# A change to a kernel

A Trainium2 kernel in raw Bass. Each change is traced through the code before it is run; then its result is given, and at the end why.

## The inputs

The reference program's inputs, by name, type and shape:

~~~text
x: float32 [2, 1024, 256]
ctx_1024: float32 [2, 77, 256]
mask_1x1xSxS2_ik0: int32 [1, 1, 1024, 77]
L0_xattn_Wq: float32 [256, 256]
L0_xattn_bq: float32 [256]
L0_xattn_Wk: float32 [256, 256]
L0_xattn_bk: float32 [256]
L0_xattn_Wv: float32 [256, 256]
L0_xattn_bv: float32 [256]
L0_xattn_Wo: float32 [256, 256]
L0_xattn_bo: float32 [256]
L0_ffn_norm_g: float32 [256]
L0_ffn_norm_b: float32 [256]
L0_ffn_slot_g: float32 [256]
L0_ffn_slot_b: float32 [256]
L0_ffn_scale: float32 [1]
L0_ffn_slot_embeds: float32 [16, 64, 256]
L0_ffn_Wg: float32 [16, 256, 512]
L0_ffn_bg: float32 [16, 512]
L0_ffn_Wu: float32 [16, 256, 512]
L0_ffn_bu: float32 [16, 512]
L0_ffn_Wd: float32 [16, 512, 256]
L0_ffn_bd: float32 [16, 256]
L1_xattn_Wq: float32 [256, 256]
L1_xattn_bq: float32 [256]
L1_xattn_Wkv: float32 [256, 512]
L1_xattn_bkv: float32 [512]
L1_xattn_Wproj: float32 [256, 256]
L1_xattn_bproj: float32 [256]
L1_ffn_P_w: float32 [64, 256]
L1_ffn_U1: float32 [12, 64]
L1_ffn_U2: float32 [12, 64]
L1_ffn_U3: float32 [12, 64]
L1_ffn_W1: float32 [12, 1024, 256]
L1_ffn_W2: float32 [12, 256, 1024]
L1_ffn_b2: float32 [12, 256]
~~~

## The kernel

This version passes the check below. Parts that the changes do not touch are left out, as marked.

~~~python
from collections import namedtuple
from contextlib import ExitStack, contextmanager
import concourse.bass as bass
from concourse import mybir
ALU = mybir.AluOpType
ACT = mybir.ActivationFunctionType
AX = mybir.AxisListType
F32 = mybir.dt.float32
BF16 = mybir.dt.bfloat16
F16 = mybir.dt.float16
I32 = mybir.dt.int32
U32 = mybir.dt.uint32
P = 128
B = 2
N = 1024
D = 256
KD = D // P
NT = N // P
S2 = 77
H = 16
DK = D // H
HC = H // KD
HG = 4
NG = H // HG
RT = P // NG
HR = RT // DK
BANK = 512
FLAT = H * S2
NCH = -(-FLAT // P)
CHR = [min(P, FLAT - c * P) for c in range(NCH)]
VH = 3
VC = DK + 1
H0 = [min(c * P // S2, H - VH) for c in range(NCH)]
VCH = B * VH * VC
CPB = BANK // VCH
VPARTS = [(P, 0, CPB), (P, CPB, NCH - 1), (CHR[-1], NCH - 1, NCH)]
EPS = 1e-5
PTG = [range(0, 2), range(2, 6), range(6, NCH)]
E0, SL, F0 = 16, 64, 512
NS = E0 * SL
CS = NS // P
KF = F0 // P
E1, HID = 12, 1024
TOP = 3
LT = (B * N * TOP + E1 * (P - 1)) // P
LTE = LT + LT % 2
R = 3
DA = 64
KH = HID // P
HH = HID // 2
KQ = KH // 2
RING = 4
AR = 4
GR = 3
QUAD = 4
# ... lines 56 to 61 stand in the diff
WH = E1 * KD * HH
ROUTER = D + R * E1
SCALE = 0.25
NEG = -1.0e9
BIG = 3.0e38
Turn = namedtuple("Turn", "kind tile seat use free half")
def wait(eng, sem, value):
    if isinstance(value, int) and value <= 0:
        return
    eng.wait_ge(sem, value)
def turn_over(pe, place, rows, n=1):
    for _ in range(n):
        pe.matmul(place, rows[:, 0:P], rows[:, 0:BANK], start=True, stop=True)
def before(j, s, n, slots=2):
    return (j, s - n) if s >= n else (j - 1, s - n + slots)
def after(j, s, n, slots=2):
    return (j, s + n) if s + n < slots else (j + 1, s + n - slots)
def tile_steps(eng, turns, step, slots=2):
    for s in range(slots):
        step(0, s, s >= 1, True, True)
    with eng.Fori(1, turns - 1) as j:
        for s in range(slots):
            step(j, s, True, True, True)
    for s in range(slots):
        step(turns - 1, s, True, s < slots - 1, s < slots - 2)
class Chain:
    def __init__(self, eng, sem, per_turn):
        self.eng, self.sem, self.per_turn = eng, sem, per_turn
    def turn(self, i):
        self.base, self.n = i * self.per_turn, 0
    def step(self, ins, hold=True):
        ins.then_inc(self.sem, 1)
        self.n += 1
        if hold:
            self.eng.wait_ge(self.sem, self.base + self.n)
    def hold(self):
        self.eng.wait_ge(self.sem, self.base + self.n)
    def end(self):
        assert self.n == self.per_turn, (self.n, self.per_turn)
def build(nc, t, out):
    xn_d = nc.dram_tensor("xn_d", (B * N, D), F32, kind="Internal").ap()
    p1_rows = [nc.dram_tensor(f"p1_d{c}", (LT * P, HH), F32, kind="Internal").ap() for c in range(2)]
    p1_d = [a.rearrange("(i p) h -> i p h", p=P) for a in p1_rows]
    h_rows = nc.dram_tensor("h_d", (B * N, HID), F32, kind="Internal").ap()
    h_half = h_rows.rearrange("r (c h) -> (r c) h", c=2)
    h_d = h_rows.rearrange("(i p) (c h) -> c i p h", p=P, c=2)
    p2_rows = nc.dram_tensor("p2_d", (B * N * TOP + LT * P, D), F32, kind="Internal").ap()
    p2_d = p2_rows[0:B * N * TOP, :].rearrange("(i p k) d -> i p k d", k=TOP, p=P)
    out_tiles = out.rearrange("b (t p) d -> (b t) p d", p=P)
    ctx = ExitStack()
    def sb(stack, name, shape, dt=F32):
        return stack.enter_context(nc.sbuf_tensor(name, shape, dt))
    def ps(stack, name, shape):
        return stack.enter_context(nc.psum_tensor(name, shape, F32))
    scopes = [(ctx, [])]
    def sem(name):
        stack, names = scopes[-1]
        names.append(stack.enter_context(nc.semaphore(name)))
        return names[-1]
    stale = []
    @contextmanager
    def stage():
        scopes.append((ExitStack(), []))
# ... lines 125 to 132 left out
    with ctx:
# ... lines 134 to 140 left out
        shared = sb(ctx, "shared", [P, QUAD * HH + TT * EP])
# ... lines 142 to 291 left out
        def slot_embeddings():
# ... lines 293 to 319 left out
            def normalise(act, c):
                act.wait_ge(se_power, 2)
                act.activation(SE[:, c, :], SE[:, c, :], ACT.Identity, bias=se_shift[:, c:c + 1], scale=se_rstd[:, c:c + 1])
            return statistics, factors, normalise
        def attention(a, layer, masked, first=False, prefetch=None):
            _, Wk, Wv, Wq, Wo, bkc, bqc, bvr = att[layer]
            st = ExitStack()
            with st:
                bob = sb(st, a + "bob", [P, D])
                if first:
# ... lines 330 to 358 left out
                if first:
# ... lines 360 to 419 left out
                if first:
# ... lines 421 to 443 left out
                if first:
                    shift_ready = sem(a + "shift_ready")
                if first:
# ... lines 447 to 450 left out
                next_begin, next_end, next_power, _ = norm_factors("n0_" if first else "n1_", TT, twice=first,
                                                                part=slice(0, NT - 1))
                with nc.Block() as block:
                    if not first:
# ... lines 455 to 469 left out
                    def _(dve):
# ... lines 471 to 520 left out
                        def step(j, s, v, w, n, a):
                            u = B * j + s
                            softmax_in(j, s, u)
                            if not first and isinstance(j, int) and u == 1:
                                end(dve)
                            if first and isinstance(j, int) and u == 2:
# ... lines 527 to 529 left out
                            if a and not first:
# ... lines 531 to 534 left out
                            if first and isinstance(j, int) and u == 0:
# ... lines 536 to 541 left out
                            if first and isinstance(j, int) and 2 <= u < 2 * B:
# ... lines 543 to 547 left out
                        if not first:
# ... lines 549 to 568 left out
                    def _(pool):
                        if first:
# ... lines 571 to 583 left out
                        def add_bias(j0, j1):
                            with pool.Fori(j0, j1) as j:
                                for s in range(B):
                                    pool.wait_ge(xn_ready, B * j + s + 1)
                                    if first:
# ... lines 589 to 591 left out
                        if first:
# ... lines 593 to 596 left out
                    def _(act):
# ... lines 598 to 602 left out
                        def queries(j, s, u):
                            act.wait_ge(q_mm, u + 1)
                            wait(act, s_mm, NG * (u - 1))
                            for m in range(KD):
                                ins = act.activation(qT[:, s, m, :], psA[:, 1, m * P:(m + 1) * P], ACT.Identity,
                                                     bias=bqc[:, m:m + 1])
# ... lines 609 to 631 left out
                        def step(j, s, v, w, n, a):
# ... lines 633 to 642 left out
                            if not first and v:
                                exponent(j, s, u)
                            if first and isinstance(j, int) and u == 2 * B - 1:
                                act.wait_ge(shift_ready, 4)
                            if first and a:
                                norm_in(*after(j, s, 2), u + 2)
                            if first and isinstance(j, int) and j == NT - 1 and s == 0:
# ... lines 650 to 653 left out
                            if first or not v:
                                exponent(j, s, u)
                        def norm_in(j, s, u):
                            i = s * NT + j
                            wait(act, xT_mm, u - 1)
                            act.activation(xn[:, s], X[:, s, j], ACT.Identity, bias=shift[:, bass.ds(i, 1)],
# ... lines 660 to 662 left out
                        if first:
# ... lines 664 to 672 left out
                        if first:
# ... lines 674 to 676 left out
                    def _(pe):
# ... lines 678 to 732 left out
                        def project(j, s, u, ev):
                            if first and isinstance(j, int) and u == 0:
# ... lines 735 to 740 left out
                        def fill(n=1):
                            turn_over(pe, psO[:, :], shared if first else sel[0:S2], n)
                        def step(j, s, v, w, n, a):
                            u = B * j + s
                            if isinstance(j, int) and u == 1 and not first:
# ... lines 746 to 753 left out
                            if first and isinstance(j, int) and u == 1:
# ... lines 755 to 767 left out
                            if first and isinstance(j, int) and u == 0:
# ... lines 769 to 791 left out
        def soft_mixture():
            st = ExitStack()
            with st:
# ... lines 795 to 813 left out
                with pre:
# ... lines 815 to 823 left out
                    psT = ps(pre, "m_psT", [P, 2, BANK])
# ... lines 825 to 828 left out
                    quads = [[psC[:, 0:BANK], psC[:, BANK:NS], psT[:, 0, :], psT[:, 1, :]],
# ... lines 830 to 860 left out
                    with nc.Block() as block:
# ... lines 862 to 963 left out
                        def _(pe):
                            def input_T(n):
# ... lines 966 to 968 left out
                                for k in range(KD):
                                    mm = pe.transpose(psT[:, n % 2, k * P:(k + 1) * P], XL[:, b, j, k * P:(k + 1) * P],
# ... lines 971 to 1053 left out
                        def _(act):
                            def input_T(n):
                                act.wait_ge(xlT_mm, n + 1)
                                wait(act, l_mm, n - 1)
                                for k in range(KD):
                                    act.activation(xT[:, n % 2, k, :], psT[:, n % 2, k * P:(k + 1) * P], ACT.Identity,
                                                   bias=gains[:, 1, k:k + 1], scale=gains[:, 0, k:k + 1]
# ... lines 1061 to 1071 left out
                            def slots_T(b, h):
                                act.wait_ge(sl_mm, 2 * b + h + 1)
                                act.activation(slT[:, 0, b, h * BANK:(h + 1) * BANK], slot_banks[0][h], ACT.Identity,
                                               bias=gains[:, 1, 0:1], scale=gains[:, 0, 0:1]).then_inc(slT_ready, 1)
                            act.wait_ge(se_mm, 1)
                            act.activation(seT[:, 0, :], psL[:, 0, :], ACT.Identity, bias=sgains[:, 1, 0:1],
# ... lines 1078 to 1100 left out
                with post:
# ... lines 1102 to 1130 left out
                    psY = psE
                    _, Wk, Wv, _, _, bkc, _, bvr = att[1]
                    with nc.Block() as block:
# ... lines 1134 to 1151 left out
                        def _(pe):
# ... lines 1153 to 1180 left out
                            def outputs(j, s, u):
                                pe.wait_ge(ecT_ready, u + 1)
                                wait(pe, cy_done, u - 1)
                                for c in range(CS):
                                    mm = pe.matmul(psY[:, s, 0:D], ecT[:, s, c, :], eos[:, s, c, :],
# ... lines 1186 to 1209 left out
                        def _(dve):
# ... lines 1211 to 1252 left out
                            def residual(j, s, u):
# ... lines 1254 to 1258 left out
                                dve.scalar_tensor_tensor(X[:, s, j], psY[:, s, 0:D], rdc[:, s:s + 1], X[:, s, j],
# ... lines 1260 to 1294 left out
                        def _(act):
# ... lines 1296 to 1298 left out
                            def exponent(j, s, u):
                                wait(act, ec_mm, u - 1)
                                wait(act, cy_step, u - 1)
                                act.activation(ec[:, s, :], L[:, s, j, :], ACT.Exp, bias=nmax[:, s, bass.ds(j, 1)],
# ... lines 1303 to 1322 left out
        def top3_mixture(W, W1, W2, Pw, U, w_ld, w1_ld, w2_ld, load_w1_part, finite):
# ... lines 1324 to 1326 left out
            with st:
# ... lines 1328 to 1353 left out
                first = sb(st, "f_first", [P, TT])
# ... lines 1355 to 1373 left out
                def pick(dve, one, r, h, lo, hi):
                    n = hi - lo
                    z, eq, least = Z[:, r, lo:hi], tmp[:, 0, lo:hi], first[:, lo:hi]
# ... lines 1377 to 1423 left out
                        start[:, 1:E1 + 1].unsqueeze(1).to_broadcast([P, LT, E1]), ALU.is_ge))
                    one.step(dve.tensor_reduce(own[:, :], past[:, :, :], AX.X, ALU.add))
                    one.step(dve.tensor_scalar(own[:, :], own[:, :], float(E1 - 1), None, ALU.min))
                    one.step(dve.tensor_copy(owner[:, r, :], own[0:1, :]))
                def match_tile(dve, i, at_used):
                    wait(dve, at_used, i - AR + 1)
                    return dve.tensor_tensor(
                        at_hit[:, i % AR], iota[:, 0:LTE].unsqueeze(1).to_broadcast([P, TOP, LTE]),
                        pdiv[:, :, i:i + 1].to_broadcast([P, TOP, LTE]), ALU.is_equal)
                def match_two(dve, i, table, numbers, digit, at_used):
                    n = table.shape[-1]
                    wait(dve, at_used, i + 1 - AR + 1)
                    return dve.tensor_tensor(
                        table[:, i % AR:i % AR + 2], numbers[:, 0:n].unsqueeze(1).unsqueeze(1).to_broadcast([P, 2, TOP, n]),
                        digit[:, :, i:i + 2].rearrange("p k t -> p t k").unsqueeze(3).to_broadcast([P, 2, TOP, n]),
                        ALU.is_equal)
                def match_row(dve, i):
                    return dve.tensor_tensor(
                        at_row[:, i % AR], iota[:, :].unsqueeze(1).to_broadcast([P, TOP, P]),
                        pmod[:, :, i:i + 1].to_broadcast([P, TOP, P]), ALU.is_equal)
                def add_tokens(pe, i, digits, found, at_used):
                    for k in range(TOP):
                        mm = pe.matmul(found[:, 0:digits * LTE], at_row[:, i % AR, k, :], at_tile[:, i % AR, k, 0:digits, :],
                                       start=i == 0 and k == 0, stop=i == TT - 1 and k == TOP - 1)
                    mm.then_inc(at_used, 1)
                def found_tokens(dve, one, r, found):
                    one.step(dve.tensor_scalar(pair[:, :], found[:, 0:LT], -1.0, 0.0, ALU.add, ALU.max))
                    one.step(dve.tensor_copy(pairi[:, 0], pair[:, :]))
                    one.step(dve.tensor_copy(toks[:, r, :], pairi[:, 0]))
                    if r == 1:
                        one.step(dve.scalar_tensor_tensor(own[:, :], found[:, 0:LT], 0.0, spare[:, :],
                                                          ALU.is_equal, ALU.mult))
                        one.step(dve.scalar_tensor_tensor(pair[:, :], pair[:, :], float(TOP), found[:, LTE:LTE + LT],
                                                          ALU.mult, ALU.add))
                        one.step(dve.tensor_tensor(pair[:, :], pair[:, :], own[:, :], ALU.add))
                        one.step(dve.tensor_copy(pairi[:, 0], pair[:, :]))
                        one.step(dve.tensor_copy(dest[:, :], pairi[:, 0]))
                        for c in range(2):
                            one.step(dve.tensor_copy(pair[:, :], toks[:, 1, :]))
                            one.step(dve.tensor_scalar(pair[:, :], pair[:, :], 2.0, float(c), ALU.mult, ALU.add))
                            one.step(dve.tensor_copy(pairi[:, 0], pair[:, :]))
                            one.step(dve.tensor_copy(half_toks[:, c, :], pairi[:, 0]))
                spent = att[1][0][:, :, :, :].rearrange("p w k d -> p (w k d)")
                xh = spent[:, 2 * HH:2 * HH + QUAD * D]
                xg = xh.rearrange("p (s d) -> p s d", s=QUAD)
                xg_ld = [sem(f"f_xg_ld{i}") for i in range(QUAD)]
                xgT_mm = sem("f1_xT_mm")
                def fetch(pool, place, source, index, done):
                    pool.indirect_dma_start(place, None, source, bass.IndirectOffsetOnAxis(ap=index, axis=0)
                                            ).then_inc(done, 16)
                def tokens(pool, i):
                    wait(pool, xgT_mm, i - QUAD + 1)
                    fetch(pool, xg[:, i % QUAD, :], xn_d, toks[:, 0, i:i + 1], xg_ld[i % QUAD])
                SUMS = 2 * TT
                FIRST = LT - WHOLE
                def turns_of_products():
                    order = [("first", i) for i in range(FIRST)]
                    for i in range(FIRST):
                        order.append(("second", i))
                        if (i + 1) * WHOLE // FIRST > i * WHOLE // FIRST:
                            order.append(("whole", FIRST + (i + 1) * WHOLE // FIRST - 1))
                    turns, used, freed, half = [], [0] * DEEP, [0] * DEEP, 0
                    for kind, i in order:
# ... lines 1487 to 1493 stand in the diff
                        for k, a in enumerate(seats):
                            freed[a] = half + n
                        turns.append(Turn(kind, i, seats[0], used[seats[0]], free, half))
                        half += n
                    assert sorted(u.tile for u in turns if u.kind != "second") == list(range(LT))
                    assert half == 2 * LT
                    return turns
                turns = turns_of_products()
                halves_of = [(n, c) for n, u in enumerate(turns) for c in ((0, 1) if u.kind == "whole" else (int(u.kind == "second"),))]
                TILES = len(halves_of)
                def landed(n, slot, ring):
                    return 16 * len([i for i in range(n) if i % ring == slot])
                main = ExitStack()
                with main:
                    xTk = sb(main, "f_xTk", [P, LT, KD, P])
                    y_part = xTk[:, :, :, :].rearrange("p i k n -> p i (k n)")
                    xn = y_part[:, LT - TT:LT, :]
                    xT = y_part[:, LT - TT - 2 * KD:LT - TT, :].rearrange("p i n -> p (i n)").rearrange(
                        "p (q s k n) -> p q s k n", q=2, s=2, k=KD)
                    PU = carve(KD * R * E1).rearrange("p (k n) -> p k n", k=KD)
                    ring = shared[:, 0:QUAD * HH].rearrange("p (s h) -> p s h", s=QUAD)
                    po = ring
                    hg = [shared[:, i * HH:(i + 1) * HH] for i in range(QUAD + 1)] + \
                         [sel[:, i * HH:(i + 1) * HH] for i in range(DEEP - QUAD - 1)]
                    hs = spent[:, 0:2 * HH].rearrange("p (s h) -> p s h", s=2)
                    hT = xh.rearrange("p (s k n) -> p s k n", s=2, k=KQ)
                    last = W[:, 0:TT * TOP * D].rearrange("p (i k d) -> p i k d", k=TOP, d=D)
                    diag = y_part[:, 0:TT // 2 * TOP // 2, :].rearrange("p i (h n) -> p (i h) n", n=P)
                    g = [a[:, 0:GR * TOP * HH].rearrange("p (s k h) -> p s k h", s=GR, k=TOP) for a in late]
                    den = sb(main, "f_den", [P, R, TT])
                    b2 = sb(main, "f_b2", [P, D])
                    dwT = shared[:, QUAD * HH:QUAD * HH + TT * EP].rearrange("p (q n) -> p q n", n=P)
                    psT = ps(main, "f1_psT", [P, 2, BANK])
                    psH = ps(main, "f1_psH", [P, 2, HH])
# ... lines 1528 to 1534 stand in the diff
                    consts = sem("f_consts")
                    xn_ready = sem("f_xn_ready")
                    xn_stored = sem("f_xn_stored")
                    pu_mm = sem("f_pu_mm")
                    pu_ready = sem("f_pu_ready")
                    xT_mm = sem("f_xT_mm")
                    r_xT_ready = sem("f_xT_ready")
                    z_mm = sem("f_z_mm")
                    z_copied = sem("f_z_copied")
                    r_step = sem("f_r_step")
                    r_chosen_ready = sem("f_chosen_ready")
                    r_count_mm = sem("f_count_mm")
                    hit_ready = sem("f_hit_ready")
                    tile_ready = sem("f_tile_ready")
                    row_ready = sem("f_row_ready")
                    list0_ready = sem("f_list0_ready")
                    r_at_used = sem("f_at_used")
                    r1_step = sem("f1_r_step")
                    gap_ready = sem("f1_gap_ready")
                    exp_ready = sem("f1_exp_ready")
                    chosen_ready = sem("f2_chosen_ready")
                    count_mm = sem("f2_count_mm")
                    hit_done = sem("f2_hit_done")
                    match_ready = sem("f2_match_ready")
                    owner_ready = sem("f2_owner_ready")
                    at_used = sem("f2_at_used")
                    list_ready = sem("f2_list_ready")
                    b2_clear = sem("f_b2_clear")
                    b2_ld = sem("f_b2_ld")
                    dwb_ready = sem("f_dwb_ready")
                    dwT_mm = sem("f_dwT_mm")
                    dwT_ready = sem("f_dwT_ready")
                    b_mm = sem("f_b_mm")
                    b_done = sem("f_b_done")
                    xT_ready = sem("f1_xT_ready")
                    h_mm = sem("f1_h_mm")
                    po_ready = sem("f_po_ready")
                    po_stored = [sem(f"f_po_stored{i}") for i in range(QUAD)]
                    g_ld = [sem(f"f_g_ld{i}") for i in range(GR)]
                    s_step = sem("f_s_step")
                    hs_ready = sem("f_hs_ready")
                    hs_stored = [sem(f"f_hs_stored{i}") for i in range(2)]
                    hg_ld = [sem(f"f_hg_ld{i}") for i in range(DEEP)]
                    hT_mm = sem("f_hT_mm")
                    hT_ready = sem("f_hT_ready")
                    y_mm = sem("f_y_mm")
                    ya_ready = sem("f_ya_ready")
                    yo_ready = sem("f_yo_ready")
                    yo_stored = sem("f_yo_stored")
                    yo_stored_diag = sem("f_yo_stored_diag")
                    diag_ready = sem("f_diag_ready")
                    last_ld = [sem(f"f_last_ld{i}") for i in range(TT // 2)]
                    last_mm = sem("f_last_mm")
                    o_step = sem("f_o_step")
                    o_ready = sem("f_o_ready")
                    stored = sem("f_stored")
                    COUNT_AT, EXP_AT, DWT_AT, MATCH_AT, TAIL_AT, SPACE, DIAG_AT, AHEAD, W2_STEP = 6, 10, 24, 26, 46, 3, 26, 5, 4
                    DIAGS = TT // 2 * TOP // 2
                    def route_sync(sp):
                        sp.dma_start(iota[:, :], t["c_iota"].partition_broadcast(P)).then_inc(ld, 16)
                        sp.dma_start(below, t["c_below"]).then_inc(ld, 16)
                        sp.dma_start(tokid[:, :], t["c_tokid"]).then_inc(ld, 16)
                        sp.dma_start(spare[:, :], t["c_spare"]).then_inc(ld, 16)
# ... lines 1598 to 1642 left out
                    def route_scalar(act):
                        def inputs_T(q):
                            act.wait_ge(xT_mm, q + 1)
                            wait(act, z_mm, q - 1)
                            act.activation(xT[:, q % 2].rearrange("p s k n -> p (s k n)"), psT[:, q % 2, :], ACT.Copy
# ... lines 1648 to 1663 left out
                    def route_gpsimd(pool):
                        power(pool)
                        pool.memset(ones_b[:, :], 1.0).then_inc(consts, 1)
                        pool.wait_ge(ld, 16 * 4)
                        pool.tensor_copy(below_b[:, :], below).then_inc(consts, 1)
                        pool.memset(b2[:, :], 0.0).then_inc(b2_clear, 1)
                        pool.wait_ge(list0_ready, 1)
                        pool.wait_ge(xn_stored, 16)
                        for i in range(QUAD):
                            tokens(pool, i)
                    def route_tensor(pe):
                        def inputs_T(q):
                            pe.wait_ge(xn_ready, 2 * q + 2)
                            wait(pe, r_xT_ready, q - 1)
                            for s in range(2):
                                for k in range(KD):
                                    mm = pe.transpose(psT[:, q % 2, (KD * s + k) * P:(KD * s + k + 1) * P],
                                                      xn[:, 2 * q + s, k * P:(k + 1) * P], ident[:, :])
                            mm.then_inc(xT_mm, 1)
                        def scores(q):
                            pe.wait_ge(r_xT_ready, q + 1)
                            for s in range(2):
                                b, j = divmod(2 * q + s, NT)
                                for k in range(KD):
                                    mm = pe.matmul(psZ[:, b, j * R * E1:(j + 1) * R * E1], xT[:, q % 2, s, k, :], PU[:, k, :],
                                                   start=k == 0, stop=k == KD - 1)
                            mm.then_inc(z_mm, 1)
                        turn_over(pe, psN, sel[0:S2])
                        inputs_T(0)
                        pe.wait_ge(w_ld, 32)
                        for k in range(KD):
                            mm = pe.matmul(psP[:, k * R * E1:(k + 1) * R * E1], Pw[:, k * P:(k + 1) * P], U[:, :], start=True, stop=True)
                        mm.then_inc(pu_mm, 1)
                        inputs_T(1)
                        turn_over(pe, psN, sel[0:S2])
                        pe.wait_ge(pu_ready, 1)
                        for q in range(TT // 2):
                            scores(q)
                            if q + 2 < TT // 2:
                                inputs_T(q + 2)
                        pe.wait_ge(consts, 2)
                        for b in range(B):
                            mm = count(pe, psN, r_chosen_ready, b * NT, (b + 1) * NT)
                        mm.then_inc(r_count_mm, 1)
                        for i in range(TT):
                            pe.wait_ge(row_ready, i + 1)
                            pe.wait_ge(tile_ready, i + 1)
                            add_tokens(pe, i, 1, psF, r_at_used)
                    with nc.Block() as block:
                        @block.gpsimd
                        def _(pool):
                            route_gpsimd(pool)
                            def all_products(c):
                                for s in range(QUAD):
                                    pool.wait_ge(po_stored[s], landed((c + 1) * LT, s, QUAD))
                            def three(u, k):
                                c, i = divmod(u, TT)
                                if k == 0:
                                    wait(pool, hs_ready, u - GR + 1)
                                fetch(pool, g[u // TT][:, u % GR, k, :], p1_rows[c], rows[:, k, i:i + 1], g_ld[u % GR])
                            def all_sums(c):
                                for s in range(2):
                                    pool.wait_ge(hs_stored[s], landed((c + 1) * TT, s, 2))
# ... lines 1727 to 1733 stand in the diff
                                else:
                                    c = int(u.kind == "second")
                                    fetch(pool, hg[u.seat], h_half, half_toks[:, c, u.tile:u.tile + 1], hg_ld[u.seat])
                            def scatter(n):
                                i = turns[n].tile
                                pool.wait_ge(yo_ready, n - FIRST + 1)
                                pool.indirect_dma_start(p2_rows, bass.IndirectOffsetOnAxis(ap=dest[:, i:i + 1], axis=0),
                                                        y_part[:, i, :], None
                                                        ).then_inc(yo_stored_diag if i < DIAGS else yo_stored, 16)
                            for i in range(QUAD, LT):
                                tokens(pool, i)
                            pool.wait_ge(list_ready, 1)
                            all_products(0)
                            for u in range(TT):
                                if u >= GR:
# ... lines 1749 to 1757 stand in the diff
                                three(TT + r // TOP, r % TOP)
                                while (done - QUAD) * TT * TOP < (r + 1) * spread_over:
                                    hidden(done)
                                    done += 1
                            for n in range(done, FIRST):
                                hidden(n)
                            all_sums(1)
                            for n in range(FIRST, len(turns)):
                                hidden(n)
                                if n >= FIRST + DEEP - 1:
                                    scatter(n - DEEP + 1)
                            for n in range(len(turns) - DEEP + 1, len(turns)):
                                scatter(n)
                        @block.tensor
                        def _(pe):
                            route_tensor(pe)
                            pe.wait_ge(list0_ready, 1)
                            pe.wait_ge(w1_ld[0], 16 * E1)
                            turn_over(pe, psN, W, 3)
                            def turn_tokens(i):
                                pe.wait_ge(xg_ld[i % QUAD], 16 * (i // QUAD + 1))
                                wait(pe, xT_ready, i - 1)
                                for k in range(KD):
                                    mm = pe.transpose(psT[:, i % 2, k * P:(k + 1) * P],
                                                      xg[:, i % QUAD, k * P:(k + 1) * P], ident[:, :])
                                mm.then_inc(xgT_mm, 1)
                            def expand(n):
                                c, i = divmod(n, LT)
                                e = pe.value_load(owner[0:1, 0, i:i + 1], min_val=0, max_val=E1 - 1)
                                if c == 1:
                                    pe.wait_ge(w1_ld[1], e * 16 + 16)
                                pe.wait_ge(xT_ready, i + 1)
                                wait(pe, po_ready, n - 1)
                                for k in range(KD):
                                    mm = pe.matmul(psH[:, n % 2, :], xTk[:, i, k, :], W1[c][:, e, k, :],
                                                   start=k == 0, stop=k == KD - 1)
                                mm.then_inc(h_mm, 1)
                            def turn_weights():
                                pe.wait_ge(dwb_ready, 1)
                                for q in range(TT * EP // P):
                                    mm = pe.transpose(psD[:, q * P:(q + 1) * P],
                                                      dwb[:, q * P // EP:(q + 1) * P // EP, :].rearrange("p t e -> p (t e)"),
                                                      ident[:, :])
                                mm.then_inc(dwT_mm, 1)
                            def bias(i):
                                q, r = divmod(i, P // EP)
                                pe.wait_ge(dwT_ready, 1)
                                pe.wait_ge(b2_ld, 16 * (P // EP))
                                wait(pe, b_done, i - 3)
                                pe.matmul(bias_banks[i % 4], dwT[r * EP:(r + 1) * EP, q, :], b2[r * EP:(r + 1) * EP, :],
                                          start=True, stop=True).then_inc(b_mm, 1)
                            def turn_hidden(m):
                                n, c = halves_of[m]
                                u = turns[n]
                                pe.wait_ge(hg_ld[u.seat], 16 * u.use)
                                wait(pe, hT_ready, m - 1)
                                for k in range(KQ):
                                    mm = pe.transpose(psV[:, m % 2, k * P:(k + 1) * P],
                                                      hg[u.seat + m - u.half][:, k * P:(k + 1) * P], ident[:, :])
                                mm.then_inc(hT_mm, 1)
                            def contract(m):
                                n, c = halves_of[m]
                                u = turns[n]
                                whole = u.kind == "whole"
                                e = pe.value_load(owner[0:1, 1, u.tile:u.tile + 1], min_val=0, max_val=E1 - 1)
# ... lines 1823 to 1829 stand in the diff
                                for k in range(KQ):
                                    mm = pe.matmul(psY[:, n % 2, 0:D], hT[:, m % 2, k, :], W2[c][:, e, k, :],
                                                   start=k == 0 and not (whole and c == 1),
                                                   stop=k == KQ - 1 and not (whole and c == 0))
                                mm.then_inc(y_mm, 1)
                            pe.wait_ge(w1_ld[0], 16 * E1)
                            turn_tokens(0)
                            pe.wait_ge(owner_ready, 1)
                            for i in range(LT):
                                if i + 1 < LT:
                                    turn_tokens(i + 1)
                                expand(i)
                                if i == COUNT_AT:
                                    count(pe, psN, chosen_ready, 0, TT).then_inc(count_mm, 1)
                                if i == DWT_AT:
                                    turn_weights()
                                j = i - MATCH_AT
                                if 0 <= j < TT:
                                    pe.wait_ge(match_ready, j + 1)
                                    add_tokens(pe, j, 2, psF, at_used)
# ... lines 1850 to 1862 stand in the diff
                                pe.wait_ge(last_ld[i % (TT // 2)], 16 * (i // (TT // 2) + 1))
                                wait(pe, o_ready, 2 * (n - 3))
                                for k in range(TOP):
                                    mm = pe.matmul(sum_banks[n % 4][:, 0:D], diag[:, n * TOP + k, :], last[:, i, k, :],
                                                   start=k == 0, stop=k == TOP - 1)
                                mm.then_inc(last_mm, 1)
                        @block.scalar
                        def _(act):
                            route_scalar(act)
                            def tokens_T(i):
                                act.wait_ge(xgT_mm, i + 1)
                                act.activation(xTk[:, i].rearrange("p k n -> p (k n)"), psT[:, i % 2, 0:KD * P],
                                               ACT.Copy).then_inc(xT_ready, 1)
                            def products(n):
                                act.wait_ge(h_mm, n + 1)
                                wait(act, po_stored[n % QUAD], 16 * (n // QUAD))
                                act.activation(po[:, n % QUAD, :], psH[:, n % 2, :], ACT.Copy).then_inc(po_ready, 1)
                            def hidden_T(m):
                                act.wait_ge(hT_mm, m + 1)
                                wait(act, y_mm, m - 1)
                                act.activation(hT[:, m % 2].rearrange("p k n -> p (k n)"), psV[:, m % 2, :], ACT.Gelu
                                               ).then_inc(hT_ready, 1)
                            def first_part(i):
                                act.activation(y_part[:, i, :], psY[:, i % 2, 0:D], ACT.Copy).then_inc(ya_ready, 1)
                            tokens_T(0)
                            for i in range(LT):
                                if i + 1 < LT:
                                    tokens_T(i + 1)
                                products(i)
                                if i == EXP_AT:
                                    act.wait_ge(gap_ready, 1)
                                    flat = wt[:, :, :, :].rearrange("p r k t -> p (r k t)")
                                    act.activation(flat, flat, ACT.Exp).then_inc(exp_ready, 1)
                                if i == DWT_AT:
                                    act.wait_ge(dwT_mm, 1)
                                    act.activation(dwT[:, :, :].rearrange("p q n -> p (q n)"), psD[:, 0:TT * EP], ACT.Copy
                                                   ).then_inc(dwT_ready, 1)
                            for i in range(LT):
                                products(LT + i)
                            hidden_T(0)
                            for m in range(TILES):
                                if m + 1 < TILES:
                                    hidden_T(m + 1)
                                if m < FIRST:
                                    act.wait_ge(y_mm, m + 1)
                                    first_part(m)
                                d = m - FIRST - DIAG_AT
                                if 0 <= d < TT // 2 * TOP:
                                    i, k = 2 * (d // TOP) + 1, d % TOP
                                    act.wait_ge(yo_stored_diag, 16 * DIAGS)
                                    act.activation(diag[:, d, :], ident[:, :], ACT.Copy, scale=wt[:, 1, k, i:i + 1]
                                                   ).then_inc(diag_ready, 1)
                            for i in range(TT):
                                act.wait_ge(o_ready, i + 1)
                                act.dma_start(out_tiles[i], Xf[:, i, :]).then_inc(stored, 16)
                            act.wait_ge(stored, 16 * TT)
                        @block.vector
                        def _(dve):
                            route_vector(dve)
                            one = Chain(dve, r1_step, 0)
                            one.turn(0)
                            owners(dve, one, 0)
                            dve.sem_inc(owner_ready, 1)
# ... lines 1926 to 1954 left out
                            def bias(i):
                                dve.wait_ge(b_mm, i + 1)
                                dve.tensor_tensor(Xf[:, i, :], bias_banks[i % 4], Xf[:, i, :], ALU.add).then_inc(b_done, 1)
# ... lines 1958 to 1981 left out
                            for i in range(TT):
                                bias(i)
# ... lines 1984 to 1987 left out
                            for n in range(FIRST, len(turns)):
                                u = turns[n]
                                if u.kind == "whole":
                                    dve.wait_ge(y_mm, u.half + 2)
                                    dve.tensor_copy(y_part[:, u.tile, :], psY[:, n % 2, 0:D]).then_inc(yo_ready, 1)
                                else:
                                    dve.wait_ge(y_mm, u.half + 1)
                                    dve.tensor_tensor(y_part[:, u.tile, :], psY[:, n % 2, 0:D], y_part[:, u.tile, :], ALU.add
# ... lines 1996 to 2015 left out
                        def _(sp):
                            route_sync(sp)
                            def store(n):
                                c, i = divmod(n, LT)
                                sp.wait_ge(po_ready, n + 1)
                                sp.dma_start(p1_d[c][i], po[:, n % QUAD, :]).then_inc(po_stored[n % QUAD], 16)
# ... lines 2022 to 2062 left out
        with a0_st, stage():
            attention("a0_", 0, True, first=True)
# ... lines 2065 to 2090 left out
def kernel(**inputs):
# ... lines 2092 to 2100 left out
    def hidden(a):
        return keep(np.asarray(a).reshape(E0, KF, P).transpose(2, 0, 1))
    seat = [m * HC + g * HR + i for g in range(NG) for m in range(KD) for i in range(HR)]
    seat = (np.array(seat)[:, None] * DK + np.arange(DK)[None, :]).reshape(-1)
    def seated(a):
        return keep(np.asarray(a)[..., seat])
    def seated_rows(a):
        return keep(np.asarray(a)[seat])
# ... lines 2109 to 2113 left out
    arrays = {
# ... lines 2115 to 2130 left out
        "m_bgT": hidden(inputs["L0_ffn_bg"]), "m_buT": hidden(inputs["L0_ffn_bu"]), "m_bd": keep(inputs["L0_ffn_bd"]),
# ... lines 2132 to 2146 left out
    aps = {n: nc.dram_tensor("in_" + n, a.shape, mybir.dt.from_np(a.dtype), kind="ExternalInput").ap()
           for n, a in arrays.items()}
    out = nc.dram_tensor("out", (B, N, D), F32, kind="ExternalOutput").ap()
# ... lines 2150 to 2152 left out
~~~

## The check

Each version is built for the chip and then run in the instruction-level simulator with its race detector on. The run must end, and the outputs must be finite and agree with the reference within bounds. A version can fail by a data race, a semaphore race, a deadlock, NaN or inf, wrong values, a read of memory that it has not written, or a refusal by the build. The simulator fills memory that was never written with NaN and refuses most reads of bytes that still belong to an earlier tile. The race detector takes semaphore waits and drains, with what follows from them, as order. Queue order serves between TensorE's matmuls and transposes, except in the row-tile case below; on another engine it does not order a compute instruction's write after an earlier compute instruction's read, whatever the distance. It also counts as data races, when nothing orders them, two engines on one PSUM bank and 32-partition quadrant, reads included; two matmuls from different row tiles of one tiling mode into one bank and quadrant; and two Pool instructions in which different Q7 cores both read or both write the same 16 partitions, the cores being counted from each operand's start partition. A wait on an engine's compute instruction covers its earlier compute instructions. Most reads of SBUF or PSUM bytes last written under another tensor's name are refused, padding included.

## Change 1, to the kernel above

~~~diff
--- before.py
+++ after.py
@@ -56,6 +56,7 @@
 DEEP = 7
 WHOLE = 7
 LATE = 4
+BIASES = 4
 TT = B * NT
 EP = 32
 EARLY = 7
@@ -1487,7 +1488,7 @@
                         if kind == "whole":
                             seats = (QUAD + 1, QUAD + 2)
                         else:
-                            seats = (i % (DEEP if kind == "first" else QUAD + 1),)
+                            seats = ((i + QUAD + 1) % DEEP if kind == "first" else i % (QUAD + 1),)
                         n = len(seats)
                         free = max(freed[a] for a in seats)
                         used[seats[0]] += 1
@@ -1528,7 +1529,7 @@
                     psV = ps(main, "f1_psV", [P, 2, HH])
                     psY = ps(main, "f1_psY", [P, 2, BANK])
                     psN, psF, psD, psP, psZ = psV[:, 0, :], psV[:, 1, :], psY[:, 0, :], psY[:, 1, :], psH
-                    bias_banks = [psT[:, 0, 0:D], psT[:, 1, 0:D], psY[:, 0, 0:D], psY[:, 1, 0:D]]
+                    bias_banks = [psT[:, h, c * D:(c + 1) * D] for c in range(2) for h in range(2)]
                     sum_banks = [psT[:, 0, :], psT[:, 1, :], psH[:, 0, :], psH[:, 1, :]]
                     HZ = NT * R * E1
                     ld = sem("f_ld")
@@ -1727,7 +1728,7 @@
                             def hidden(n):
                                 u = turns[n]
                                 wait(pool, hT_mm, u.free)
-                                if u.kind == "first" and u.tile == QUAD:
+                                if u.kind == "first" and u.seat == QUAD and u.use == 1:
                                     pool.wait_ge(b_mm, TT)
                                 if u.kind == "whole":
                                     fetch(pool, sel[:, 0:HID], h_rows, toks[:, 1, u.tile:u.tile + 1], hg_ld[u.seat])
@@ -1749,9 +1750,11 @@
                                     pool.wait_ge(h_mm, LT + SPACE * u)
                                 for k in range(TOP):
                                     three(u, k)
+                            all_sums(0)
+                            for n in range(DEEP - QUAD - 1):
+                                hidden(n)
                             all_products(1)
-                            all_sums(0)
-                            for n in range(QUAD):
+                            for n in range(DEEP - QUAD - 1, QUAD):
                                 hidden(n)
                             done, spread_over = QUAD, FIRST - QUAD - LATE
                             for r in range(TT * TOP):
@@ -1823,7 +1826,7 @@
                                 pe.wait_ge(w2_ld[c], e * 16 + 16)
                                 pe.wait_ge(hT_ready, m + 1)
                                 if n < 2:
-                                    pe.wait_ge(b_done, TT)
+                                    pe.wait_ge(dwT_ready, 1)
                                 elif m == u.half:
                                     pe.wait_ge(ya_ready, min(n - 1, FIRST))
                                     wait(pe, yo_ready, n - 1 - FIRST)
@@ -1850,13 +1853,13 @@
                             pe.wait_ge(w1_ld[1], 16 * EARLY)
                             for i in range(LT):
                                 expand(LT + i)
-                            for i in range(TT):
-                                bias(i)
                             turn_hidden(0)
                             for m in range(TILES):
                                 if m + 1 < TILES:
                                     turn_hidden(m + 1)
                                 contract(m)
+                                for i in range(BIASES * m, min(BIASES * (m + 1), TT)):
+                                    bias(i)
                             pe.wait_ge(diag_ready, TT // 2 * TOP)
                             for i in range(1, TT, 2):
                                 n = i // 2
~~~

### Trace

Step 1. The hunks in order.
- `BIASES = 4`: a new constant, the number of bias matmuls per contraction.
- Seats: a "first" tile i moves from seat `i % DEEP` to `(i + QUAD + 1) % DEEP`. This touches `hg`, `hg_ld`, and the `free` and `use` counts.
- `bias_banks`: from four banks (psT 0, psT 1, psY 0, psY 1) to four half-banks of psT.
- `hidden`: the `b_mm` wait moves from tile 4 to the first use of seat 4.
- gpsimd: `all_sums(0)` and the first two `hidden` calls go ahead of `all_products(1)`.
- `contract`, n < 2: waits on `dwT_ready` 1 instead of `b_done` TT.
- PE: `bias` leaves its own loop and runs four at a time after `contract(0)` to `contract(3)`.

Step 2. Constants. TT = 16. LT = (6144 + 1524) // 128 = 59, and FIRST = 59 - 7 = 52. Seats of first tiles 0 to 7 are 5, 6, 0, 1, 2, 3, 4, 5. `hg` takes seats 0 to 4 from `shared` and seats 5 and 6 from `sel`. Seats 0 to 3 overlay `ring`/`po`. Seat 4 is `shared[:, QUAD*HH:...]`, which is also `dwT` (TT*EP = 512 columns = HH).

Step 3. Can the early `hidden(0)` and `hidden(1)` overwrite stored products? They fill seats 5 and 6 in `sel`, which are not `po`. They read `h_half`, and `all_sums(0)` now stands before them. `hidden(2)` goes to seat 0 after `all_products(1)`. The printed earlier PE reads of `sel` are the `turn_over(pe, psN, sel[0:S2])` calls in `route_tensor`. `list0_ready` and `list_ready`, which gpsimd waits for, come well after them, although the DVE lines that raise these are left out. No fault shows here.

Step 4. Does seat 4 still wait for the last read of `dwT`? Tile 6 is the first with seat 4. `used` is incremented before the Turn is built, so `use` is 1 and `u.seat == QUAD and u.use == 1` holds for it. `pool.wait_ge(b_mm, TT)` then covers all 16 reads of `dwT`.

Step 5. Can that wait deadlock? `b_mm` reaches 16 after `contract(3)`, which stands behind `turn_hidden(4)`, and so needs fetches 0 to 4. In the spreading loop spread_over = 44. At r = 0, 0 < 44 issues `hidden(4)`. At r = 1, 48 < 88 issues `hidden(5)`. At r = 2, 96 < 132 issues `hidden(6)`, which blocks. Fetches 0 to 5 are already issued, with free = 0, so PE can pass `contract(3)`. The three gathers for sum 16 are also out. The DVE sums between are left out, but no cycle shows on the printed lines.

Step 6. Is psY bank 0 free for `contract(0)`? Its earlier content is `psD`, read by the ACT copy that raises `dwT_ready`. The new wait on `dwT_ready` 1 orders that read before the write. Bank 1 was `psP`, whose `pu_ready` PE waited for in `route_tensor`. Since biases no longer use psY, dropping `b_done` TT loses nothing there.

Step 7. Removing the bias loop also removes its `b_done` waits ahead of `turn_hidden(0)`, which writes psV, formerly `psN` and `psF`. What orders DVE's `found_tokens` read of `psF`? `turn_hidden` waits on `hg_ld`. That fetch was issued after `pool.wait_ge(list_ready, 1)`, and it uses `half_toks`, which is made from those reads. The chain holds, provided the unseen increment of `list_ready` follows `found_tokens`.

Step 8. The new `bias_banks` comprehension has c outside and h inside. The entries are:
- 0: psT bank 0, columns 0 to 255
- 1: psT bank 1, columns 0 to 255
- 2: psT bank 0, columns 256 to 511
- 3: psT bank 1, columns 256 to 511

Each half is 256 fp32 = 1 KiB, so two fill one 2 KiB bank. The older contents of psT, token transposes, were read by ACT before `xT_ready` 59, which the last `expand` awaited.

Step 9. Is two biases per bank ordered against the DVE reader? `bias(i)` has `wait(pe, b_done, i - 3)`, unchanged, which guarantees only that biases 0 to i - 4 have been read. By hand, after `contract(0)`:
- `bias(0)` writes bank 0 and raises `b_mm` to 1. DVE's `dve.wait_ge(b_mm, i + 1)` passes and it reads `bias_banks[0]` in bank 0.
- `bias(1)` writes bank 1.
- `bias(2)` waits for `b_done` ≥ -1, which `wait` skips, and writes bank 0 columns 256 to 511.

Nothing makes that write wait for DVE's read of `bias_banks[0]`. The `dwT_ready` and `b2_ld` waits were already satisfied. In the middle, `bias(6)` waits for `b_done` ≥ 3, so the read of bias 4 in bank 0 may still be open. At the end, `bias(15)` waits for 12, and the read of bias 13 in bank 1 may be open. Disjoint columns do not help: the Trainium skill's PSUM page says two engines on one bank and quadrant collide whatever the address. M = 128, so all four quadrants are touched.

Step 10. Are the two matmuls themselves ordered? `bias(i)` contracts over `dwT[r * EP:(r + 1) * EP, q, :]` with r = i % 4, 32 rows starting at partition 32r. `bias(0)` is in row tile 0 and `bias(2)` in row tile 2. Both now write psT bank 0 on the same quadrants, with no completion wait between them. TensorE queue order does not serve between matmuls from different row tiles of one tiling mode into one bank and quadrant, and the skill states that different row tiles may not access one bank at the same time. With four banks, the tiles sharing a bank were i and i + 4: the same row tile, with the read awaited by `b_done`. That match is now broken on both counts.

Step 11. Remaining places. `start=True` on the second half clears bits for the whole bank, but each bias is a single matmul, so no sum is lost. For n ≥ 2, `contract` keeps its `ya_ready` waits, and `first_part` reads psY alone. `sum_banks` reuses psT only after the contractions.

Step 12. Weighing. The bank sharing of steps 9 and 10 is met at `bias(2)`, straight after the first contraction, and is unordered by any printed wait on every schedule. No deadlock, bad index or illegal operand was found ahead of it. The expected result is a data race on psT bank 0, between `bias(2)` and either `bias(0)` or DVE's read of it.

Verdict before the run: it fails with a data race (chance of passing: 4 in 100).

### Result

The version failed with a data race.

~~~text
PsumBankConflict: PSUM bank conflict (core 0): PE WRITE(f1_psT) and the earlier PE WRITE(f1_psT) both use PSUM bank 0, partitions 0-31, and nothing orders them: the earlier instruction is PE instruction #2750 and engine PE is only synchronized with PE instructions through #2741. PSUM collision: two Tensor Engine matmuls from different row tiles (stationary operands at SBUF partitions 0 and 64, tiling mode 32x128) write the same PSUM bank quadrant (partitions 0-127 and 0-127) without ordering. The PE array runs different row tiles of one tiling mode concurrently; on trn2 this is NRT error 1004 (PSUM_COLLISION) at 4 or more fp32 columns per matmul and silently wrong sums at 1-2 columns.
Prior Instruction I-9867 :  PE Matmult wait:S[f_b2_ld]>=64 out=[dt.float32@f1_psT_set:[[1024, 128], [1, 256]]] in=[dt.float32@f_b2_set:[[256, 32], [1, 256]], dt.float32@shared_set+2048:[[2560, 32], [1, 128]]] start_tensor_calc=True stop_tensor_calc=True tile_size=(32, 128) tile_position=(0, 0)  update:S[f_b_mm]++1
Current Instruction I-9873 :  PE Matmult wait:S[f_b2_ld]>=64 out=[dt.float32@f1_psT_set+256:[[1024, 128], [1, 256]]] in=[dt.float32@f_b2_set+16384:[[256, 32], [1, 256]], dt.float32@shared_set+165888:[[2560, 32], [1, 128]]] start_tensor_calc=True stop_tensor_calc=True tile_size=(32, 128) tile_position=(64, 0)  update:S[f_b_mm]++1
~~~

## Trying a fix

Step 10 found it: I-9867 is `bias(0)`, stationary partition 0, and I-9873 is `bias(2)`, partition 64, both in `f1_psT` bank 0. Four distinct banks are needed; `psH` is idle after `products`, covered by `hT_ready` before `contract(0)`. That cures step 9's reader overlap too.

~~~diff
--- before.py
+++ after.py
@@ -1530,5 +1530,5 @@
                     psY = ps(main, "f1_psY", [P, 2, BANK])
                     psN, psF, psD, psP, psZ = psV[:, 0, :], psV[:, 1, :], psY[:, 0, :], psY[:, 1, :], psH
-                    bias_banks = [psT[:, h, c * D:(c + 1) * D] for c in range(2) for h in range(2)]
+                    bias_banks = [psT[:, 0, 0:D], psT[:, 1, 0:D], psH[:, 0, 0:D], psH[:, 1, 0:D]]
                     sum_banks = [psT[:, 0, :], psT[:, 1, :], psH[:, 0, :], psH[:, 1, :]]
                     HZ = NT * R * E1
~~~

Biases i and i + 4 alone share a bank; they use one row tile, and `b_done` ≥ i - 3 covers the earlier read. `hT_ready` 1 follows every ACT read of `psH`, while later `yo_ready` waits cover DVE's bias reads before `sum_banks` reuses these banks. No space is added. The remaining risk is a hidden fault in the reordered gathers or left-out DVE loops; none shows in print, so a pass is likely. Chance of passing: 88 in 100.

The patched version passed the check.

The run bears out the bank assignment and shows that `contract(0)`'s `hT_ready` wait covers ACT's last reads of `psH` without a further wait; it was not run on a chip. The patch cures the fault and adds no wait. Four banks are needed only because the `b_done` wait stays at i - 3; with two banks, a wait for `b_done` ≥ i - 1 would order both the matmuls and the reads that share a bank. It keeps the interleaved biases and leaves psY to `contract`. The gather and seat hunks passed only together with it. The forecast rightly left the DVE loops that are not printed as a risk.

## Why change 1 failed

The deciding rule is in the message and on the Trainium skill's PSUM page: matmuls of different row tiles of one tiling mode may not write one bank and quadrant unordered. Before the change, four banks matched the period of four row tiles, so biases that shared a bank used the same row tile, with the `b_done` wait between them.

A chip would be harmed: the page gives error 1004 at 4 or more fp32 columns per matmul, and each write has 256.

The trace in hindsight. Step 10 decided it. Step 9's race, DVE reading `bias_banks[0]` while `bias(2)` writes, is real by the code but is not the pair reported, and it was not run on its own. The patched version does not have it, since biases that share a bank stand behind `b_done`.

Step 3 is false in "The printed earlier PE reads of `sel` are the `turn_over(pe, psN, sel[0:S2])` calls in `route_tensor`": `fill` in `attention` also reads `sel[0:S2]` when not `first`. Its conclusion is unaffected.

Steps 3, 5 and 7 leaned on left-out DVE lines; the patched version keeps those hunks and passes, which settles them for the simulator.

To carry over. When small-K matmuls whose row tile rotates with the index are packed into fewer PSUM banks, check for each pair of one tiling mode sharing a bank and quadrant that the row tile matches or a completion wait or an explicit drain lies between, and that each write still waits for every earlier read of its bank and quadrant by another engine; disjoint columns do not help.
